# Graph attention, layer norm, then a top-2 mixture-of-experts feed-forward

A Trainium2 kernel in raw Bass, and a series of changes to it. Each change is traced through the code, then its result is given.

The kernel builds step tables that pair edge tiles with destination-node tiles, projects the nodes into `z_table`, runs the attention edge phase, then normalises and routes tokens and applies the experts. In `edge_phase` the loop runs over blocks of `SB` = 32 steps: Pool gathers rows, the vector engine builds one-hot matrices, scores, maxima and weighted rows `y`, the scalar engine applies `Exp` and copies turned tiles, and the tensor engine turns one-hots and sums `y` into `out_ps`. The vector engine moves those sums into `K["acc"]` when the node tile changes and at each block's end. The expert phase pipelines gather, transposes, two matrix products, `Gelu` and an accumulating scatter over `ST_` slot tiles. Engines are ordered by hand-counted semaphores, and most double-buffered tiles are indexed by `u`.

## The inputs

The reference program's inputs, by name, type and shape:

~~~text
x: float32 [6250, 256]
src: int32 [100000]
dst: int32 [100000]
L0_gnn_W: float32 [4, 256, 64]
L0_gnn_att: float32 [4, 128]
L0_ffn_gamma: float32 [256]
L0_ffn_beta: float32 [256]
L0_ffn_Wr: float32 [256, 8]
L0_ffn_br: float32 [8]
L0_ffn_W1: float32 [8, 256, 512]
L0_ffn_b1: float32 [8, 512]
L0_ffn_W2: float32 [8, 512, 256]
L0_ffn_b2: float32 [8, 256]
~~~

## The kernel

This version passes the check below. Parts that the changes do not touch are left out, as marked.

~~~python
from contextlib import ExitStack
import concourse.bass as bass
from concourse import mybir
P = 128
F32 = mybir.dt.float32
I32 = mybir.dt.int32
ALU = mybir.AluOpType
ACT = mybir.ActivationFunctionType
AX_X = mybir.AxisListType.X
DVE_ONLY = (mybir.EngineType.DVE,)
PE_ONLY = (mybir.EngineType.PE,)
WHY_IN_RANGE = "the table is clamped on the chip to the buffer's range"
N_NODES, N_EDGES = 6250, 100000
D = 256
HEADS, HD = 4, 64
HB = HD + 1
ROW = HEADS * HB + HEADS
E, TOPK, HID = 8, 2, 512
NT = -(-N_NODES // P) + 1
NP = NT * P
PAD_ROW = (NT - 1) * P
ET = -(-N_EDGES // P)
PAD_DST = 8191
SB = 32
NB = -(-(ET + NT - 2) // SB)
NB += NB % 2
STEPS = NB * SB
SJ = -(-(STEPS + 1) // P)
SP = SJ * P
ST_ = TOPK * N_NODES // P + E + 1
ST_ += ST_ % 2
SLOTS = ST_ * P
BIG = 1e30
EPS = 1e-5
SLOPE, NEG = 0.01, -1000.0
class Chain:
    def __init__(self, eng, sem, base=0):
        self.eng, self.sem, self.base, self.n = eng, sem, base, 0
    def __call__(self, ins):
        self.n += 1
        ins.then_inc(self.sem, 1)
        self.eng.wait_ge(self.sem, self.base + self.n)
class Mem:
    def __init__(self, nc, ctx):
        self.nc, self.ctx = nc, ctx
    def sb(self, name, shape, dt=F32):
        return self.ctx.enter_context(self.nc.sbuf_tensor(name, shape, dt))
    def ps(self, name, shape):
        return self.ctx.enter_context(self.nc.psum_tensor(name, shape, F32))
    def sem(self, name):
        return self.ctx.enter_context(self.nc.semaphore(name))
    def sems(self, name, n):
        return [self.sem(f"{name}{i}") for i in range(n)]
# ... lines 54 to 59 left out
        def _(pool):
            link = Chain(pool, made)
            link(nc.gpsimd.memset(K["ident"][:], 0.0))
            link(nc.gpsimd.affine_select(out=K["ident"][:], in_=K["ident"][:], compare_op=ALU.not_equal, fill=1.0,
                                         base=0, pattern=[[-1, P]], channel_multiplier=1))
            link(nc.gpsimd.iota(K["iota_row"][:], pattern=[[1, P]], base=0, channel_multiplier=0,
                                allow_small_or_imprecise_dtypes=True))
            link(nc.gpsimd.iota(K["iota_col"][:], pattern=[[0, 1]], base=0, channel_multiplier=1,
                                allow_small_or_imprecise_dtypes=True))
            link(nc.gpsimd.memset(K["ones"][:], 1.0))
            link(nc.gpsimd.memset(K["eps"][:], EPS))
def step_table_phase(nc, K, dram, src, dst):
    CH = ET // 2
    with ExitStack() as ctx:
# ... lines 74 to 102 left out
        def _(sp):
            for j, col in ((0, 0), (1, P - 1)):
                sp.dma_start(ends[0:1, j, :], dst[:, col:col + 1].rearrange("e o -> o e")).then_inc(in_s, 16)
            sp.wait_ge(in_s, 32)
            lp = (N_EDGES - 1) % P
            sp.dma_start(ends[0:1, 1, ET - 1:ET], dst[ET - 1:ET, lp:lp + 1]).then_inc(in_s, 16)
            sp.wait_ge(e_done, 1)
            sp.dma_start(e_dram[1:1 + SP].rearrange("(j p) -> p j", p=P), e_int[:]).then_inc(tbl_out, 16)
            for at in (0, SP + 1):
                sp.dma_start(e_dram[at:at + 1].rearrange("(a b) -> a b", b=1), last_tile[:]).then_inc(tbl_out, 16)
            sp.dma_start(n_dram[0:SP].rearrange("(j p) -> p j", p=P), n_int[:]).then_inc(tbl_out, 16)
            sp.wait_ge(tbl_out, 64)
            for o in range(2):
                sp.dma_start(idx[:, o * 2, :], e_dram[2 * o:2 * o + SP].rearrange("(j p) -> p j", p=P)
                             ).then_inc(idx_in, 16)
            sp.dma_start(K["step_node"][:], n_dram[0:STEPS + SB].rearrange("(a s) -> a s", a=1)).then_inc(idx_in, 16)
            sp.wait_ge(flags_done, 1)
            for o in range(2):
                sp.dma_start(flag_dram[o].rearrange("(j p) i -> p j i", p=P), same[:, o]).then_inc(flags_out, 16)
            sp.wait_ge(flags_out, 32)
            for o, name in enumerate(("reset_fwd", "reset_bwd")):
                for h in range(HEADS):
                    sp.dma_start(K[name][h * SB:(h + 1) * SB],
                                 flag_dram[o, 0:STEPS].rearrange("(b k) i -> k b i", k=SB)).then_inc(rep_in, 16)
            sp.wait_ge(rep_in, 16 * 2 * HEADS)
            sp.wait_ge(idx_in, 48)
        @block.gpsimd
        def _(pool):
            nc.gpsimd.iota(iota_e[:], pattern=[[1, ET]], base=0, channel_multiplier=0,
                           allow_small_or_imprecise_dtypes=True).then_inc(pool_c, 1)
            nc.gpsimd.iota(s_col[:], pattern=[[P, SJ]], base=0, channel_multiplier=1,
                           allow_small_or_imprecise_dtypes=True).then_inc(pool_c, 1)
            nc.gpsimd.memset(last_tile[:], ET - 1).then_inc(pool_c, 1)
            pool.wait_ge(idx_in, 48)
            pool.wait_ge(e_done, 1)
            for j in range(SJ):
                for o in (0, 2):
                    nc.gpsimd.indirect_dma_start(
                        out=rows[:, o, j, :], out_offset=None, in_=dst,
                        in_offset=bass.IndirectOffsetOnAxis(ap=idx[:, o, j:j + 1], axis=0)).then_inc(rows_in, 16)
                for out, table in ((rows[:, 1, j, :], dst), (srow[:, j, :], src)):
                    nc.gpsimd.indirect_dma_start(
                        out=out, out_offset=None, in_=table,
                        in_offset=bass.IndirectOffsetOnAxis(ap=e_int[:, j:j + 1], axis=0)).then_inc(rows_in, 16)
        @block.tensor
        def _(pe):
            pe.wait_ge(row_done, 1)
            for a in range(2):
                for c in range(2):
                    mm = nc.tensor.matmul(pb[:, 2 * a + c, 0:CH], K["ones"][0:1, :], row[0:1, a, c * CH:(c + 1) * CH],
                                          start=True, stop=True)
            mm.then_inc(bc_done, 1)
            pe.wait_ge(flags_done, 1)
            for n in range(2 * SJ):
                if n >= 2:
                    pe.wait_ge(copied, n - 1)
                source = (locf, srcf)[n % 2]
                nc.tensor.transpose(pt[:, n % 2, 0:P], source[:, n // 2, :], K["ident"][:]).then_inc(turned, 1)
# ... lines 161 to 204 left out
def chain_table_phase(nc, K):
    with ExitStack() as ctx:
# ... lines 207 to 212 left out
        def _(pe):
            pe.wait_ge(first_done, 1)
            nc.tensor.matmul(pf[:, 0:NB], K["ones"][0:1, :], first[:], start=True, stop=True).then_inc(f_bc, 1)
        @block.vector
        def _(dve):
            v = nc.vector
            link = Chain(dve, dch)
            v.tensor_copy(first[:], K["loc_dst"][0:1, 0:STEPS].rearrange("a (b k) -> a b k", k=SB)[:, :, 0]
                          ).then_inc(first_done, 1)
            for o, name in enumerate(("reset_fwd", "reset_bwd")):
                link(v.tensor_reduce(K["whole"][:, o, :], K[name][:], AX_X, ALU.min))
            link(v.tensor_scalar(K["goes_on"][:], K["reset_fwd"][0:1, :, 0], 0.0, None, ALU.is_equal))
            dve.wait_ge(f_bc, 1)
            link(v.tensor_scalar(K["first_node"][:], pf[:, 0:NB], K["iota_col"][:, 0:1], None, ALU.is_equal))
# ... lines 227 to 240 left out
def node_phase(nc, K, dram, x, W, att):
    ZC = HEADS * HD
    CHUNKS = 5
    TC = NT // CHUNKS
    with ExitStack() as ctx:
# ... lines 246 to 262 left out
        def _(sp):
            for c in range(CHUNKS):
                sp.dma_start(xr[:, c * TC:(c + 1) * TC, :],
                             x[c * TC * P:(c + 1) * TC * P, :].rearrange("(t p) d -> p t d", p=P)
                             ).then_inc(x_in[c], 16)
                if c == 0:
                    for h in range(HEADS):
                        sp.dma_start(w_in[:, :, h, :], W[h].rearrange("(k p) f -> p k f", p=P)).then_inc(w_s, 16)
                    sp.dma_start(att_in[:], att.rearrange("(a h) c -> a (h c)", a=1)).then_inc(w_s, 16)
            with sp.Fori(0, NT // 2) as i:
                for u in range(2):
                    sp.wait_ge(z_copied, i * 2 + (u + 1))
                    sp.dma_start(dram["z_table"][bass.ds((i * 2 + u) * P, P), :], zrow[:, u, :]
                                 ).then_inc(z_out[u], 16)
            for u in range(2):
                sp.wait_ge(z_out[u], 16 * (NT // 2))
        @block.tensor
        def _(pe):
            pe.sem_inc(xn_free, 2)
            pe.wait_ge(w_s, 16 * (HEADS + 1))
            pe.wait_ge(K["setup"], 1)
            nc.tensor.matmul(a_ps[:], K["ones"][0:1, :], att_in[:], start=True, stop=True).then_inc(att_bc, 1)
            pe.wait_ge(w_ready, 1)
            with pe.Fori(0, NT // 2) as i:
                for u in range(2):
                    pe.wait_ge(xn_done, i * 2 + (u + 1))
                    for k in range(2):
                        mm = nc.tensor.transpose(t_ps[:, u, k * P:(k + 1) * P], xn[:, u, k * P:(k + 1) * P],
                                                 K["ident"][:])
                    mm.then_inc(xt_done, 1)
                    pe.wait_ge(xt_copied, i * 2 + (u + 1))
                    pe.wait_ge(z_free, i * 2 + (u + 1))
                    for k in range(2):
                        mm = nc.tensor.matmul(z_ps[:, u, 0:ZC + 2 * HEADS], xT[:, u, k, :], w_all[:, k, :],
                                              start=(k == 0), stop=(k == 1))
                    mm.then_inc(z_done, 1)
        @block.scalar
        def _(act):
            act.wait_ge(var_ready, 1)
            nc.scalar.activation(rstd[:], rstd[:], ACT.Sqrt, bias=K["eps"][:, 0:1]).then_inc(std_ready, 1)
            with act.Fori(0, NT // 2) as i:
                for u in range(2):
                    act.wait_ge(xt_done, i * 2 + (u + 1))
                    act.wait_ge(z_free, i * 2 + (u + 1))
                    nc.scalar.copy(xT[:, u].rearrange("p k n -> p (k n)"), t_ps[:, u, 0:2 * P]).then_inc(xt_copied, 1)
        @block.vector
        def _(dve):
# ... lines 310 to 331 left out
            def normalise(t, u, count):
                dve.wait_ge(xt_done, count) if count is not None else None
                v.tensor_scalar(xn[:, u], xr[:, bass.ds(t, 1), :].rearrange("p a c -> p (a c)"),
                                mean[:, bass.ds(t, 1)], rstd[:, bass.ds(t, 1)],
# ... lines 336 to 340 left out
            def take_rows(t, u, i):
                dve.wait_ge(z_done, t + 1)
                if i is not None:
                    dve.wait_ge(z_out[u], i * 16)
                v.tensor_copy(zrow[:, u, 0:HEADS * HB].rearrange("p (h f) -> p h f", h=HEADS)[:, :, 0:HD],
                              z_ps[:, u, 0:ZC].rearrange("p (h f) -> p h f", h=HEADS)).then_inc(zch, 1)
                v.tensor_copy(zrow[:, u, HEADS * HB:], z_ps[:, u, ZC:ZC + HEADS]).then_inc(zch, 1)
                v.tensor_copy(K["ed"][:, bass.ds(t, 1), :].rearrange("p a h -> p (a h)"),
                              z_ps[:, u, ZC + HEADS:ZC + 2 * HEADS]).then_inc(z_free, 1)
                dve.wait_ge(zch, t * 2 + 2)
                dve.sem_inc(z_copied, 1)
            for u in range(2):
                take_rows(u, u, None)
# ... lines 354 to 361 left out
def lasting(nc, ctx):
    m = Mem(nc, ctx)
    return {
        "ident": m.sb("ident", [P, P]), "iota_row": m.sb("iota_row", [P, P]), "iota_col": m.sb("iota_col", [P, 1]),
        "ones": m.sb("ones", [P, P]), "eps": m.sb("eps", [P, 1]), "setup": m.sem("setup"),
        "acc": m.sb("acc", [P, NT, HEADS * HB]),
    }
def graph_tables(nc, ctx):
    m = Mem(nc, ctx)
    return {
        "step_node": m.sb("step_node", [1, STEPS + SB], I32),
        "loc_dst": m.sb("loc_dst", [P, SP]),
        "src_idx": m.sb("src_idx", [P, SP], I32),
        "reset_fwd": m.sb("reset_fwd", [P, NB, P]),
        "reset_bwd": m.sb("reset_bwd", [P, NB, P]),
        "whole": m.sb("whole", [P, 2, NB]),
        "goes_on": m.sb("goes_on", [1, NB]), "first_node": m.sb("first_node", [P, NB]),
        "ed": m.sb("ed", [P, NT, HEADS]),
    }
# ... lines 381 to 388 left out
def edge_phase(nc, K, dram):
    G4 = SB // 4
    S8 = SB // 8
    HK = HEADS * (SB + 1)
    Y = 4
    with ExitStack() as ctx:
# ... lines 395 to 405 left out
        mx4, dl4, g4 = m.sb("mx4", [1, HEADS]), m.sb("dl4", [1, HEADS]), m.sb("g4", [1, HEADS])
        node_scale = m.sb("node_scale", [P, HEADS])
        whole_now = m.sb("whole_now", [P, 2])
        wt = m.sb("weights", [P, 2, HEADS, SB])
        y = m.sb("weighted", [P, Y, HEADS * HB])
        t_ps, ed_ps, e_ps = m.ps("oh_ps", [P, 2, 512]), m.ps("ed_ps", [P, 512]), m.ps("e_ps", [P, 512])
        small, out_ps = m.ps("small_ps", [P, 512]), m.ps("out_ps", [P, 2, 512])
        gath, rows_free, idx_c = m.sems("gathered", 2), m.sem("rows_free"), m.sem("idx_copied")
        issuing = m.sem("edge_gathers_issuing")
        oh_built, oh_free, oht_ps, oht_sb, oht_free = (m.sem("oh_built"), m.sem("oh_free"), m.sem("oht_ps"),
                                                       m.sem("oht_sb"), m.sem("oht_free"))
        ed_done, dch = m.sem("ed_done"), m.sem("dve_edge")
        sc_ready, sc_turned, ends_ready, ends_turned = (m.sem("sc_ready"), m.sem("sc_turned"), m.sem("ends_ready"),
                                                        m.sem("ends_turned"))
        chain_ready, init_done, dl_ready, g_done, enter_ready = (m.sem("chain_ready"), m.sem("init_done"), m.sem("dl_ready"),
                                                    m.sem("g_done"), m.sem("enter_ready"))
        gm_ready, gm_bc, x_ready, x_turned, w_done = (m.sem("gm_ready"), m.sem("gm_bc"), m.sem("x_ready"),
                                                      m.sem("x_turned"), m.sem("w_done"))
        y_ready, mm_done, acc_done = m.sem("y_ready"), m.sem("mm_done"), m.sem("acc_done")
        sums_ok = m.sem("sums_ok")
        block = ctx.enter_context(nc.Block())
        def heads(ap):
            return ap.rearrange("a (h k) -> a h k", h=HEADS)
        @block.gpsimd
        def _(pool):
            pool.sem_inc(rows_free, 2)
            with pool.Fori(0, NB // 2) as i:
                for u in range(2):
                    pool.wait_ge(rows_free, i * 2 + (u + 1))
                    nc.gpsimd.tensor_copy(idx[:, u], K["src_idx"][:, bass.ds(i * (2 * SB) + u * SB, SB)]
                                          ).then_inc(idx_c, 1)
                    pool.wait_ge(idx_c, i * 2 + (u + 1))
                    pool.sem_inc(issuing, 1)
                    for k in range(SB):
                        nc.gpsimd.indirect_dma_start(
                            out=rows[:, u, k, :], out_offset=None, in_=dram["z_table"],
                            in_offset=bass.IndirectOffsetOnAxis(ap=idx[:, u, k:k + 1], axis=0)
                        ).then_inc(gath[u], 16)
        @block.tensor
        def _(pe):
            ident = K["ident"][:]
            pe.sem_inc(oht_free, 2)
            pe.sem_inc(oh_free, 2)
            def turn_group(b, u, g):
                pe.wait_ge(oh_built, b * S8 + (g // 2 + 1))
                for q in range(4):
                    mm = nc.tensor.transpose(t_ps[:, g % 2, q * P:(q + 1) * P], onehot[:, u, g * 4 + q, :], ident)
                mm.then_inc(oht_ps, 1)
            def dst_scores(b, g, node):
                pe.wait_ge(oht_sb, b * G4 + (g + 1))
                for q in range(4):
                    k = g * 4 + q
                    mm = nc.tensor.matmul(ed_ps[:, k * HEADS:(k + 1) * HEADS], onehot_t[:, g % 2, q, :],
                                          K["ed"][:, bass.ds(node[k % 8], 1), :].rearrange("p a h -> p (a h)"),
                                          start=True, stop=True)
                mm.then_inc(ed_done, 1)
            def nodes_of(b, g):
                return nc.values_load_multi_w_load_instructions(
                    K["step_node"][0:1, bass.ds(b * SB + g * 4, 8)], engines=PE_ONLY, min_val=0,
                    max_val=NT - 1, skip_runtime_bounds_check_because=WHY_IN_RANGE)[1]
            pe.sem_inc(mm_done, Y)
            node = None
            for g in range(G4):
                turn_group(0, 0, g)
                if g % 2 == 0:
                    node = nodes_of(0, g)
                dst_scores(0, g, node)
            with pe.Fori(0, NB // 2) as i:
                for u in range(2):
                    b = i * 2 + u
# ... lines 476 to 493 left out
                    for g in range(G4):
                        for q in range(4):
                            k = g * 4 + q
                            pe.wait_ge(y_ready, b * SB + (k + 1))
                            if k:
                                pe.wait_ge(sums_ok, b * SB + k)
                            nc.tensor.matmul(out_ps[:, u, 0:HEADS * HB], onehot[:, u, k, :], y[:, k % Y],
                                             start=(k == 0), stop=True, skip_group_check=True).then_inc(mm_done, 1)
                        if g:
                            dst_scores(b + 1, g - 1, node)
                        if g % 2 == 0:
                            node = nodes_of(b + 1, g)
                        turn_group(b + 1, 1 - u, g)
                    dst_scores(b + 1, G4 - 1, node)
        @block.scalar
        def _(act):
            def copy_turned(b, groups):
                for g in groups:
                    act.wait_ge(oht_ps, b * G4 + (g + 1))
                    act.wait_ge(ed_done, b * G4 + (g - 1)) if not isinstance(b, int) else (
                        act.wait_ge(ed_done, g - 1) if g >= 2 else None)
                    nc.scalar.copy(onehot_t[:, g % 2].rearrange("p q n -> p (q n)"), t_ps[:, g % 2, :]
                                   ).then_inc(oht_sb, 1)
            copy_turned(0, range(G4))
            with act.Fori(0, NB // 2) as i:
                for u in range(2):
                    b = i * 2 + u
                    act.wait_ge(dl_ready, b + 1)
                    nc.scalar.activation(g4[:], dl4[:], ACT.Exp).then_inc(g_done, 1)
                    act.wait_ge(x_turned, b + 1)
                    nc.scalar.activation(wt[:, u].rearrange("p h k -> p (h k)"), e_ps[:, 0:P], ACT.Exp
                                         ).then_inc(w_done, 1)
                    copy_turned(b + 1, range(G4))
        @block.vector
        def _(dve):
            v = nc.vector
            PER = 26
            def build_onehots(b, u, groups):
                for g in groups:
                    loc = K["loc_dst"][:, bass.ds(b * SB + g * 8, 8)]
                    v.tensor_tensor(onehot[:, u, g * 8:(g + 1) * 8, :],
                                    loc.unsqueeze(2).broadcast_to([P, 8, P]),
                                    K["iota_row"][:].unsqueeze(1).broadcast_to([P, 8, P]),
                                    ALU.is_equal).then_inc(oh_built, 1)
            start = Chain(dve, dch)
            start(v.memset(ends[:], -BIG))
            dve.sem_inc(acc_done, 1)
            build_onehots(0, 0, range(S8))
            with dve.Fori(0, NB // 2) as i:
                for u in range(2):
                    b = i * 2 + u
                    link = Chain(dve, dch, i * (2 * PER) + (u * PER + 1))
                    link(v.tensor_copy(whole_now[:], K["whole"][:, :, bass.ds(b, 1)].rearrange("p o b -> p (o b)")))
                    dve.wait_ge(ed_done, b * G4 + G4)
                    dve.wait_ge(gath[u], i * (16 * SB) + 16 * SB)
                    es = rows[:, u, :, HEADS * HB:ROW].rearrange("p k h -> p h k")
                    link(v.tensor_tensor(sc2[:], ed_ps[:, 0:P].rearrange("p (k h) -> p h k", h=HEADS), es, ALU.add))
                    link(v.scalar_tensor_tensor(out=sc[:], in0=sc2[:], scalar=SLOPE, in1=sc2[:], op0=ALU.mult,
                                                op1=ALU.max))
                    link(v.tensor_scalar(sc2[:], sc[:], 0.0, NEG, ALU.is_equal, ALU.mult))
                    v.tensor_tensor(sc[:], sc[:], sc2[:], ALU.add).then_inc(sc_ready, 1)
                    dve.wait_ge(sc_turned, b + 1)
                    rf = K["reset_fwd"][:, bass.ds(b, 1), :].rearrange("p a i -> p (a i)")
                    rb = K["reset_bwd"][:, bass.ds(b, 1), :].rearrange("p a i -> p (a i)")
                    v.tensor_tensor_scan(fwd[:], rf, e_ps[:, 0:P], -BIG, ALU.add, ALU.max).then_inc(ends_ready, 1)
                    v.tensor_tensor_scan(bwd[:, ::-1], rb, e_ps[:, 0:P][:, ::-1],
                                         -BIG, ALU.add, ALU.max).then_inc(ends_ready, 1)
                    dve.wait_ge(ends_turned, b + 1)
                    for o in range(2):
                        link(v.tensor_copy(
                            ends[0:1, o].rearrange("a x (h k) -> a (x h) k", h=HEADS)[:, :, 1 - o:1 - o + SB],
                            small[0:1, 2 * o * P:(2 * o + 2) * P].rearrange("a (x k) -> a x k", k=SB)))
                    v.tensor_tensor_scan(chain[0:1, 0], ends[0:1, 0, 1], ends[0:1, 0, 0], -BIG, ALU.add, ALU.max
                                         ).then_inc(chain_ready, 1)
                    v.tensor_tensor_scan(chain[0:1, 1, ::-1], ends[0:1, 1, 1, ::-1], ends[0:1, 1, 0, ::-1], -BIG,
                                         ALU.add, ALU.max).then_inc(chain_ready, 1)
                    dve.wait_ge(chain_ready, b * 2 + 2)
                    for o in range(2):
                        v.tensor_copy(heads(enter[0:1, o]), heads(chain[0:1, o])[:, :, o:o + SB]
                                      ).then_inc(enter_ready, 1)
                    carry = heads(ends[0:1, 0, 0])[:, :, 0]
                    link(v.tensor_tensor(mx4[:], carry, heads(chain[0:1, 1])[:, :, 0], ALU.max))
                    link(v.tensor_tensor(dl4[:], carry, mx4[:], ALU.subtract))
                    v.tensor_scalar(dl4[:], dl4[:], K["goes_on"][:, bass.ds(b, 1)], None, ALU.mult
                                    ).then_inc(dl_ready, 1)
                    link(v.tensor_copy(carry, heads(chain[0:1, 0])[:, :, SB]))
                    dve.wait_ge(init_done, b + 1)
                    link(v.tensor_copy(init[:], small[:, 0:2]))
                    v.tensor_tensor_scan(fwd[:], rf, e_ps[:, 0:P], init[:, 0:1], ALU.add, ALU.max).then_inc(dch, 1)
                    link.n += 1
                    link(v.tensor_tensor_scan(bwd[:, ::-1], rb, e_ps[:, 0:P][:, ::-1], init[:, 1:2], ALU.add, ALU.max))
                    dve.wait_ge(g_done, b + 1)
                    v.tensor_scalar(g4[:], g4[:], 1.0, None, ALU.subtract).then_inc(gm_ready, 1)
                    link(v.tensor_tensor(top[:], fwd[:], bwd[:], ALU.max))
                    v.tensor_tensor(top[:], e_ps[:, 0:P], top[:], ALU.subtract).then_inc(x_ready, 1)
                    dve.wait_ge(gm_bc, b + 1)
                    link(v.tensor_scalar(node_scale[:], small[:, 0:HEADS], K["first_node"][:, bass.ds(b, 1)], 1.0,
                                         ALU.mult, ALU.add))
                    dve.wait_ge(w_done, b + 1)
                    for k in range(SB + 1):
                        if k < SB:
                            dve.wait_ge(mm_done, b * SB + (k + 1))
                            v.tensor_tensor(y[:, k % Y].rearrange("p (h f) -> p h f", h=HEADS),
                                            rows[:, u, k, 0:HEADS * HB].rearrange("p (h f) -> p h f", h=HEADS),
                                            wt[:, u, :, k:k + 1].broadcast_to([P, HEADS, HB]), ALU.mult
                                            ).then_inc(y_ready, 1)
                        j = k - 1
                        if j >= 0 and j % 8 == 0 or k == 0:
                            first = max(j, 0)
                            if k == 0 or j:
                                _, nodes = nc.values_load_multi_w_load_instructions(
                                    K["step_node"][0:1, bass.ds(b * SB + first, 9)], engines=DVE_ONLY, min_val=0,
                                    max_val=NT - 1, skip_runtime_bounds_check_because=WHY_IN_RANGE)
                        sums = K["acc"][:, bass.ds(nodes[max(j, 0) % 8], 1), :]
                        flat = sums.rearrange("p a f -> p (a f)")
                        if k == 0:
                            dve.wait_ge(acc_done, b + 1)
                            link(v.tensor_tensor(sums.rearrange("p a (h f) -> p (a h) f", h=HEADS),
                                                 sums.rearrange("p a (h f) -> p (a h) f", h=HEADS),
                                                 node_scale[:].unsqueeze(2).broadcast_to([P, HEADS, HB]), ALU.mult))
                        elif k < SB:
                            with dve.If(nodes[j % 8] != nodes[j % 8 + 1]):
                                dve.wait_ge(mm_done, b * SB + (j + 1 + Y))
                                v.tensor_tensor(flat, out_ps[:, u, 0:HEADS * HB], flat, ALU.add)
                                dve.drain()
                                v.memset(out_ps[:, u, 0:HEADS * HB], 0.0)
                                dve.drain().then_inc(sums_ok, 1)
                            with dve.Else():
                                dve.sem_inc(sums_ok, 1)
                        else:
                            dve.wait_ge(mm_done, b * SB + (SB + Y))
                            v.tensor_tensor(flat, out_ps[:, u, 0:HEADS * HB], flat, ALU.add).then_inc(acc_done, 1)
                            dve.sem_inc(sums_ok, 1)
                            dve.sem_inc(rows_free, 1)
                        if k % 8 == 0 and k < SB:
                            build_onehots(b + 1, 1 - u, range(k // 8, k // 8 + 1))
                    while link.n < PER:
                        link.n += 1
                        dve.sem_inc(dch, 1)
            dve.wait_ge(acc_done, NB + 1)
def token_phase(nc, K, M, dram, x, gamma, beta, Wr, br, W1, b1, W2, b2, out):
    CHUNKS = 10
    TC = NT // CHUNKS
    NR = NT * E
    KT = TOPK * NT
    acc, table = K["acc"], dram["slot_table"]
    with ExitStack() as ctx:
        m = Mem(nc, ctx)
        xin = m.sb("x_chunk", [P, 2, TC, D])
        stats, mean, rstd, tmp = (m.sb("stats2", [P, NT, 6]), m.sb("mean2", [P, NT]), m.sb("rstd2", [P, NT]),
                                  m.sb("ln_tmp2", [P, NT]))
        den, den2 = m.sb("den", [P, NT, HEADS]), m.sb("den2", [P, NT, HEADS])
        att = m.sb("att_out", [P, 2, D])
        gam, bet, br_b = m.sb("gamma_b", [P, D]), m.sb("beta_b", [P, D]), m.sb("br_b", [P, E])
        wr = m.sb("wr", [P, 2, E])
        xT = m.sb("xT2", [P, 2, 2, P])
        lg, lg2 = m.sb("logits", [P, NT, E]), m.sb("logits2", [P, NT, E])
        iota_e, valid = m.sb("iota_expert", [P, E]), m.sb("valid", [P, NT])
# ... lines 652 to 677 left out
        def tile(t):
            return acc[:, bass.ds(t, 1), 0:D].rearrange("p a f -> p (a f)")
        @block.sync
        def _(sp):
# ... lines 682 to 684 left out
            for o, a in ((gam, gamma), (bet, beta), (br_b, br)):
                sp.dma_start(o[:], a.rearrange("(o d) -> o d", o=1).broadcast_to([P, a.shape[0]])
                             ).then_inc(small_in, 16)
            sp.dma_start(wr[:], Wr.rearrange("(k p) e -> p k e", p=P)).then_inc(small_in, 16)
# ... lines 689 to 695 left out
            for c in range(CHUNKS):
                sp.wait_ge(x_used, (c + 1) * TC)
                sp.dma_start(out[c * TC * P:(c + 1) * TC * P, :].rearrange("(t p) d -> p t d", p=P),
                             acc[:, c * TC:(c + 1) * TC, 0:D]).then_inc(x1_out, 16)
            with sp.Fori(0, NT // 2) as i:
                for u in range(2):
# ... lines 702 to 708 left out
        def _(pool):
# ... lines 710 to 713 left out
            link(g.memset(blank[:, :, 1], 0))
            pool.sem_inc(made, 1)
            link(g.iota(iota_e[:], pattern=[[1, E]], base=0, channel_multiplier=0, **kw))
            link(g.iota(tok_f[:], pattern=[[P, NT]], base=0, channel_multiplier=1, **kw))
# ... lines 718 to 722 left out
            link(g.affine_select(out=before[:], in_=K["ones"][:], compare_op=ALU.is_gt, fill=0.0, base=0,
                                 pattern=[[1, P]], channel_multiplier=-1))
            pool.sem_inc(made, 1)
            pool.wait_ge(pay_done, 1)
            pool.wait_ge(blank_out, 16)
# ... lines 728 to 747 left out
        def _(pe):
            pe.wait_ge(small_in, 64)
            with pe.Fori(0, NT // 2) as i:
                for u in range(2):
                    pe.wait_ge(norm_c, i * 2 + (u + 1))
                    for k in range(2):
                        mm = nc.tensor.transpose(t_ps[:, u, k * P:(k + 1) * P], M["xn_now"][:, u, k * P:(k + 1) * P],
                                                 K["ident"][:])
                    mm.then_inc(xt_done, 1)
                    pe.wait_ge(xt_cp, i * 2 + (u + 1))
                    pe.wait_ge(l_free, i * 2 + (u + 1))
                    for k in range(2):
                        mm = nc.tensor.matmul(l_ps[:, u, 0:E], xT[:, u, k, :], wr[:, k, :], start=(k == 0),
                                              stop=(k == 1))
                    mm.then_inc(l_done, 1)
            pe.wait_ge(oh_done, 1)
            pe.wait_ge(made, 2)
            for k in range(TOPK):
                rhs = oh[:, k].rearrange("p t e -> p (t e)")
                nc.tensor.matmul(r_ps[:, k, 0:NR], before[:], rhs, start=True, stop=True)
                mm = nc.tensor.matmul(r_ps[:, 2 + k, 0:NR], K["ones"][:], rhs, start=True, stop=True)
            mm.then_inc(r_done, 1)
        @block.scalar
        def _(act):
            for k in range(2):
                act.dma_start(M["w1"][:, k].rearrange("p (e h) -> p e h", e=E),
                              W1[:, k * P:(k + 1) * P, :].rearrange("e p h -> p e h")).then_inc(w_in, 16)
            for k in range(4):
                act.dma_start(M["w2"][:, k].rearrange("p (e h) -> p e h", e=E),
                              W2[:, k * P:(k + 1) * P, :].rearrange("e p h -> p e h")).then_inc(w_in, 16)
            act.dma_start(M["b1"][:], b1.rearrange("(o e) h -> o (e h)", o=1).broadcast_to([P, E * HID])
                          ).then_inc(w_in, 16)
            act.dma_start(M["b2"][:], b2.rearrange("(o e) h -> o (e h)", o=1).broadcast_to([P, E * D])
                          ).then_inc(w_in, 16)
            for n in range(2):
                act.wait_ge(var_ready, n + 1)
                nc.scalar.activation(rstd[:], rstd[:], ACT.Sqrt, bias=K["eps"][:, 0:1]).then_inc(std_ready, 1)
            with act.Fori(0, NT // 2) as i:
                for u in range(2):
                    act.wait_ge(xt_done, i * 2 + (u + 1))
                    act.wait_ge(l_free, i * 2 + (u + 1))
                    nc.scalar.copy(xT[:, u].rearrange("p k n -> p (k n)"), t_ps[:, u, 0:2 * P]).then_inc(xt_cp, 1)
            act.wait_ge(ex_in, 1)
            nc.scalar.activation(wgt[:, 1, :], wgt[:, 1, :], ACT.Exp).then_inc(ex_out, 1)
            act.wait_ge(w_in, 16 * 8)
        @block.vector
        def _(dve):
# ... lines 795 to 801 left out
            for c in range(CHUNKS):
                dve.wait_ge(x_in[c % 2], 16 * (c // 2 + 1))
                with dve.Fori(0, TC) as i:
                    t = i + c * TC
                    a = acc[:, bass.ds(t, 1), :].rearrange("p a (h f) -> p (a h) f", h=HEADS)
                    v.tensor_tensor(att[:, 0].rearrange("p (h f) -> p h f", h=HEADS), a[:, :, 0:HD],
                                    den[:, bass.ds(t, 1), :].rearrange("p a h -> p (a h)").unsqueeze(2)
                                    .broadcast_to([P, HEADS, HD]), ALU.mult).then_inc(ach, 1)
                    dve.wait_ge(ach, t + 1)
                    v.tensor_tensor(tile(t), att[:, 0], xin[:, c % 2, bass.ds(i, 1), :].rearrange("p a d -> p (a d)"),
# ... lines 812 to 833 left out
            def take_logits(t, u):
                dve.wait_ge(l_done, t + 1)
                v.tensor_tensor(lg[:, bass.ds(t, 1), :].rearrange("p a e -> p (a e)"), l_ps[:, u, 0:E], br_b[:],
                                ALU.add).then_inc(l_free, 1)
# ... lines 838 to 904 left out
def expert_phase(nc, K, M, dram, out):
    table = dram["slot_table"]
    with ExitStack() as ctx:
# ... lines 908 to 927 left out
        def _(sp):
            sp.dma_start(raw[:].rearrange("t p c -> t (p c)"),
                         table[0:(ST_ + 2) * P, :].rearrange("(t p) c -> t (p c)", p=P)).then_inc(raw_in, 16)
        @block.gpsimd
        def _(pool):
            g = nc.gpsimd
            def gather(t, u, n):
                g.tensor_copy(g_idx[:, u:u + 1], tok[:, bass.ds(t, 1)]).then_inc(ic, 1)
                pool.wait_ge(ic, n + 1)
                pool.sem_inc(issuing, 1)
                g.indirect_dma_start(out=xg[:, u], out_offset=None, in_=dram["xn"],
                                     in_offset=bass.IndirectOffsetOnAxis(ap=g_idx[:, u:u + 1], axis=0)
# ... lines 940 to 943 left out
            def pair(i):
                for u in range(2):
                    pool.wait_ge(xt_done, i * 2 + (u + 1))
                    gather(i * 2 + (u + 2), u, i * 4 + (2 * u + 2))
                    pool.wait_ge(ysb_done, i * 2 + (u + 1))
                    if u or not isinstance(i, int):
                        pool.wait_ge(scat, i * 32 + 16 * u)
                    pool.sem_inc(y_free, 1)
                    g.tensor_copy(s_idx[:, u:u + 1], tok[:, bass.ds(i * 2 + u, 1)]).then_inc(ic, 1)
                    pool.wait_ge(ic, i * 4 + (2 * u + 4))
                    pool.sem_inc(issuing, 1)
                    g.indirect_dma_start(out=out, in_=ysb[:, u], in_offset=None, compute_op=ALU.add,
                                         out_offset=bass.IndirectOffsetOnAxis(ap=s_idx[:, u:u + 1], axis=0)
# ... lines 957 to 964 left out
        def _(pe):
# ... lines 966 to 994 left out
            def experts(t, n):
                return nc.values_load_multi_w_load_instructions(
                    M["tile_expert"][0:1, bass.ds(t, n)], engines=PE_ONLY, min_val=0, max_val=E - 1,
                    skip_runtime_bounds_check_because=WHY_IN_RANGE)[1]
            turn_x(0, 0, None)
            up(0, 0, experts(0, 1)[0])
            turn_x(1, 0, 1)
            with pe.Fori(0, ST_ // 2) as i:
                ex = experts(i * 2, 3)
                for u in range(2):
                    t = i * 2 + u
                    turn_h(u, t)
                    pe.wait_ge(hb_done, t + 1)
                    up(1 - u, t + 1, ex[u + 1])
                    turn_x(u, i + 1, t + 2)
                    pe.wait_ge(y_ps_free, t + 1)
                    down(u, t, ex[u])
        @block.scalar
        def _(act):
            def copy_x(u, t):
                act.wait_ge(xt_done, t + 1)
                nc.scalar.copy(xT[:, u].rearrange("p k n -> p (k n)"), x_ps[:, 0, 0:2 * P]).then_inc(xt_cp, 1)
            copy_x(0, 0)
            copy_x(1, 1)
            with act.Fori(0, ST_ // 2) as i:
                for u in range(2):
                    t = i * 2 + u
                    act.wait_ge(hb_done, t + 2)
                    nc.scalar.activation(hg[:, u], hb[:, u], ACT.Gelu).then_inc(hg_done, 1)
                    copy_x(u, t + 2)
        @block.vector
        def _(dve):
            v = nc.vector
            link = Chain(dve, dch)
            dve.sem_inc(y_free, 1)
            dve.sem_inc(y_ps_free, 2)
            dve.sem_inc(hb_done, 1)
            dve.wait_ge(raw_in, 16)
            link(v.tensor_copy(M["slot_w"][0:ST_ + 2, :], raw[:, :, 1].bitcast(F32)))
            v.tensor_copy(rawf[:], raw[:, :, 0]).then_inc(rawf_done, 1)
            dve.wait_ge(s_t, 1)
            link(v.tensor_copy(tok[:], s_ps[:, 0:ST_ + 2]))
            link(v.tensor_copy(wgt[:], s_ps[:, P:P + ST_ + 2]))
            dve.sem_inc(ready, 1)
            dve.wait_ge(M["weights_in"], 16 * 8)
            def experts(t, n):
                return nc.values_load_multi_w_load_instructions(
                    M["tile_expert"][0:1, bass.ds(t, n)], engines=DVE_ONLY, min_val=0, max_val=E - 1,
                    skip_runtime_bounds_check_because=WHY_IN_RANGE)[1]
            def bias_h(u, t, e):
                dve.wait_ge(h_done, t + 1)
                v.tensor_tensor(hb[:, u], h_ps[:, u, :], M["b1"][:, bass.ds(e * HID, HID)], ALU.add
                                ).then_inc(hb_done, 1)
            bias_h(0, 0, experts(0, 1)[0])
            with dve.Fori(0, ST_ // 2) as i:
                ex = experts(i * 2, 3)
                for u in range(2):
                    t = i * 2 + u
                    dve.wait_ge(ht_done, t + 1)
                    v.tensor_copy(hT[:, u].rearrange("p k n -> p (k n)"), t_ps[:, u, :]).then_inc(ht_cp, 1)
                    bias_h(1 - u, t + 1, ex[u + 1])
                    dve.wait_ge(y_done, t + 1)
                    dve.wait_ge(y_free, t + 1)
                    v.tensor_tensor(ysb[:, u], y_ps[:, u, 0:D], M["b2"][:, bass.ds(ex[u] * D, D)], ALU.add
                                    ).then_inc(y_ps_free, 1)
                    dve.wait_ge(y_ps_free, t + 3)
                    v.tensor_scalar(ysb[:, u], ysb[:, u], wgt[:, bass.ds(t, 1)], None, ALU.mult).then_inc(ysb_done, 1)
def build(nc, x, src, dst, W, att, gamma, beta, Wr, br, W1, b1, W2, b2, out):
    def scratch(name, shape, dt):
        return nc.dram_tensor(name, shape, dt, kind="Internal").ap()
    dram = {
        "z_table": scratch("z_table", (NP, ROW), F32), "xn": scratch("xn_rows", (NP, D), F32),
        "step_edge_tile": scratch("step_edge_tile", (SP + 2,), I32),
        "step_node_tile": scratch("step_node_tile", (SP,), I32), "flags": scratch("step_flags", (2, SP, P), F32),
        "slot_table": scratch("slot_table", ((ST_ + 2 + 2 * TOPK) * P, 2), I32),
    }
    with ExitStack() as ctx:
        K = lasting(nc, ctx)
        constants_phase(nc, K)
        with ExitStack() as graph:
            K.update(graph_tables(nc, graph))
# ... lines 1076 to 1079 left out
        M = expert_buffers(nc, ctx)
        token_phase(nc, K, M, dram, x, gamma, beta, Wr, br, W1, b1, W2, b2, out)
        expert_phase(nc, K, M, dram, out)
def kernel(x, src, dst, L0_gnn_W, L0_gnn_att, L0_ffn_gamma, L0_ffn_beta, L0_ffn_Wr, L0_ffn_br, L0_ffn_W1,
# ... lines 1084 to 1100 left out
    args = [nc.dram_tensor(name, a.shape, mybir.dt.from_np(a.dtype), kind="ExternalInput").ap()
            for name, a in arrays.items()]
    out = nc.dram_tensor("out", (NP, D), F32, kind="ExternalOutput").ap()
# ... lines 1104 to 1107 left out
~~~

## The check

Each version is built for the chip and then run in the instruction-level simulator with its race detector on. The run must end, and the outputs must be finite and agree with the reference within bounds. A version can fail by a data race (a PSUM bank conflict among them), a semaphore race, a deadlock, NaN or inf, wrong values, a read of memory that it has not written, or a refusal by the build. The simulator fills memory that was never written with NaN and refuses most reads of bytes that still belong to an earlier tile.

## Change 1, to the kernel above

~~~diff
--- before.py
+++ after.py
@@ -1019,16 +1019,14 @@
             with act.Fori(0, ST_ // 2) as i:
                 for u in range(2):
                     t = i * 2 + u
-                    act.wait_ge(hb_done, t + 2)
+                    act.wait_ge(hb_done, t + 1)
                     nc.scalar.activation(hg[:, u], hb[:, u], ACT.Gelu).then_inc(hg_done, 1)
                     copy_x(u, t + 2)
         @block.vector
         def _(dve):
             v = nc.vector
             link = Chain(dve, dch)
-            dve.sem_inc(y_free, 1)
             dve.sem_inc(y_ps_free, 2)
-            dve.sem_inc(hb_done, 1)
             dve.wait_ge(raw_in, 16)
             link(v.tensor_copy(M["slot_w"][0:ST_ + 2, :], raw[:, :, 1].bitcast(F32)))
             v.tensor_copy(rawf[:], raw[:, :, 0]).then_inc(rawf_done, 1)
@@ -1054,7 +1052,7 @@
                     v.tensor_copy(hT[:, u].rearrange("p k n -> p (k n)"), t_ps[:, u, :]).then_inc(ht_cp, 1)
                     bias_h(1 - u, t + 1, ex[u + 1])
                     dve.wait_ge(y_done, t + 1)
-                    dve.wait_ge(y_free, t + 1)
+                    dve.wait_ge(y_free, t)
                     v.tensor_tensor(ysb[:, u], y_ps[:, u, 0:D], M["b2"][:, bass.ds(ex[u] * D, D)], ALU.add
                                     ).then_inc(y_ps_free, 1)
                     dve.wait_ge(y_ps_free, t + 3)
~~~

The change removes the vector engine's opening increments of `y_free` and `hb_done` and lowers by one the scalar engine's wait on `hb_done` and the vector engine's wait on `y_free`. Two things are to be checked: whether the tensor engine's unedited `pe.wait_ge(hb_done, t + 1)` can always be met before `up`, and whether `ysb[:, u]` is rewritten only after the scatter that reads it has finished.

In the printed code `bias_h` alone now raises `hb_done`, once a tile, so it reads t + 1 after `bias_h` of tile t. The scalar engine's lowered wait admits the same state as in the version it starts from. The tensor engine's `pe.wait_ge(hb_done, t + 1)` becomes stricter: it asks for `bias_h` of tile t instead of t − 1. That instruction waits on `h_done` for `up` of tile t, and stands behind a wait on `ht_done` for `turn_h` of tile t − 1. Both calls come earlier in the tensor engine's program, and `bias_h(0, 0, ...)` precedes the loop. The vector queue's waits before that, for tile t − 2, rest on `down` of that tile and on Pool's steps up to t − 3, which are earlier too. The wait needs nothing issued after it.

`y_free` loses one increment and its wait one count, so the vector engine still needs t of Pool's `pool.sem_inc(y_free, 1)`. The t-th, in Pool's step t − 1, follows `pool.wait_ge(scat, i * 32 + 16 * u)`, which is 16(t − 1). At 16 a DMA, scatters 0 to t − 2 have landed. Scatter t − 2 is the last reader of `ysb[:, u]` before tile t rewrites it.

Verdict: it passes the check.

Result: the version passed the check.

## Change 2, to the kernel above

~~~diff
--- before.py
+++ after.py
@@ -422,7 +422,7 @@
         gm_ready, gm_bc, x_ready, x_turned, w_done = (m.sem("gm_ready"), m.sem("gm_bc"), m.sem("x_ready"),
                                                       m.sem("x_turned"), m.sem("w_done"))
         y_ready, mm_done, acc_done = m.sem("y_ready"), m.sem("mm_done"), m.sem("acc_done")
-        sums_ok = m.sem("sums_ok")
+        sums_ok, moved = m.sem("sums_ok"), m.sem("sums_moved")
         block = ctx.enter_context(nc.Block())
         def heads(ap):
             return ap.rearrange("a (h k) -> a h k", h=HEADS)
@@ -614,10 +614,8 @@
                         elif k < SB:
                             with dve.If(nodes[j % 8] != nodes[j % 8 + 1]):
                                 dve.wait_ge(mm_done, b * SB + (j + 1 + Y))
-                                v.tensor_tensor(flat, out_ps[:, u, 0:HEADS * HB], flat, ALU.add)
-                                dve.drain()
-                                v.memset(out_ps[:, u, 0:HEADS * HB], 0.0)
-                                dve.drain().then_inc(sums_ok, 1)
+                                v.tensor_tensor(flat, out_ps[:, u, 0:HEADS * HB], flat, ALU.add).then_inc(moved, 1)
+                                v.memset(out_ps[:, u, 0:HEADS * HB], 0.0).then_inc(sums_ok, 1)
                             with dve.Else():
                                 dve.sem_inc(sums_ok, 1)
                         else:
~~~

The change removes both drains from the `dve.If` branch, attaches increments of a new semaphore `moved` and of `sums_ok` to the add and the memset, and adds no wait on `moved`. Two things are to be checked: whether the memset of `out_ps` is ordered after the add's read of it, and whether every later access to the `flat` row of `K["acc"]` is ordered after that add's write.

The add in the branch reads `out_ps[:, u, 0:HEADS * HB]`, 260 columns, and raises `moved` when it completes. The next vector instruction is the memset, which writes the same 260 columns. Between them stands no drain and no wait; the preceding `dve.wait_ge(mm_done, b * SB + (j + 1 + Y))` covers matmuls, not the add, which comes after it. Both instructions sit on one queue, which fixes their issue order. The Trainium skill's VectorE page says that the flush after each operation is not a data-visibility fence, and that a following instruction which is not held starts earlier. The memset has no input, no printed vector instruction writes PSUM from another quadrant, and the add has no pointer scalar that would hold it. So the memset may write `out_ps` with the add's read of it still open, an unordered write after read at the first node change inside a block.

For the `flat` row, `moved` counts the add's completion, and no line waits on it. Every later access to `K["acc"]` comes after this memset in program order, so the conflict on `out_ps` is met first.

Verdict: it fails with a data race.

Result: the version failed with a data race.

~~~text
RaceCondition: Single-core race (core 0)
WRITE(out_ps) without proper synchronization with prior op READ(out_ps) which is DVE instruction #383, but this WRITE is only synchronized with DVE instructions through #381.
Prior Instruction I-3132 : DVE TensorTensor out=[dt.float32@acc_set:R[DVE_tmp_3137][[13000, 128], [1, 260]]] in=[dt.float32@out_ps_set:[[1024, 128], [1, 260]], dt.float32@acc_set:R[DVE_tmp_3137][[13000, 128], [1, 260]]] op=AluOpType.add  update:S[sums_moved]++1
Current Instruction I-3139 : DVE Memset out=[dt.float32@out_ps_set:[[1024, 128], [1, 260]]] mode=Const constant=0  update:S[sums_ok]++1
~~~

## Change 3, to the kernel above

~~~diff
--- before.py
+++ after.py
@@ -592,45 +592,35 @@
                     dve.wait_ge(w_done, b + 1)
                     for k in range(SB + 1):
                         if k < SB:
-                            dve.wait_ge(mm_done, b * SB + (k + 1))
-                            v.tensor_tensor(y[:, k % Y].rearrange("p (h f) -> p h f", h=HEADS),
+                            v.tensor_tensor(y[:, k % 2].rearrange("p (h f) -> p h f", h=HEADS),
                                             rows[:, u, k, 0:HEADS * HB].rearrange("p (h f) -> p h f", h=HEADS),
                                             wt[:, u, :, k:k + 1].broadcast_to([P, HEADS, HB]), ALU.mult
                                             ).then_inc(y_ready, 1)
-                        j = k - 1
-                        if j >= 0 and j % 8 == 0 or k == 0:
-                            first = max(j, 0)
-                            if k == 0 or j:
-                                _, nodes = nc.values_load_multi_w_load_instructions(
-                                    K["step_node"][0:1, bass.ds(b * SB + first, 9)], engines=DVE_ONLY, min_val=0,
-                                    max_val=NT - 1, skip_runtime_bounds_check_because=WHY_IN_RANGE)
-                        sums = K["acc"][:, bass.ds(nodes[max(j, 0) % 8], 1), :]
-                        flat = sums.rearrange("p a f -> p (a f)")
+                        if k % 8 == 0 and k < SB:
+                            nodes_before = nodes if k else None
+                            _, nodes = nc.values_load_multi_w_load_instructions(
+                                K["step_node"][0:1, bass.ds(b * SB + k, 8)], engines=DVE_ONLY, min_val=0,
+                                max_val=NT - 1, skip_runtime_bounds_check_because=WHY_IN_RANGE)
                         if k == 0:
-                            dve.wait_ge(acc_done, b + 1)
-                            link(v.tensor_tensor(sums.rearrange("p a (h f) -> p (a h) f", h=HEADS),
-                                                 sums.rearrange("p a (h f) -> p (a h) f", h=HEADS),
-                                                 node_scale[:].unsqueeze(2).broadcast_to([P, HEADS, HB]), ALU.mult))
-                        elif k < SB:
-                            with dve.If(nodes[j % 8] != nodes[j % 8 + 1]):
-                                dve.wait_ge(mm_done, b * SB + (j + 1 + Y))
-                                v.tensor_tensor(flat, out_ps[:, u, 0:HEADS * HB], flat, ALU.add)
-                                dve.drain()
-                                v.memset(out_ps[:, u, 0:HEADS * HB], 0.0)
-                                dve.drain().then_inc(sums_ok, 1)
-                            with dve.Else():
-                                dve.sem_inc(sums_ok, 1)
+                            dve.wait_ge(acc_done, b * SB)
+                            a = K["acc"][:, bass.ds(nodes[0], 1), :].rearrange("p a (h f) -> p (a h) f", h=HEADS)
+                            link(v.tensor_tensor(a, a, node_scale[:].unsqueeze(2).broadcast_to([P, HEADS, HB]),
+                                                 ALU.mult))
                         else:
-                            dve.wait_ge(mm_done, b * SB + (SB + Y))
-                            v.tensor_tensor(flat, out_ps[:, u, 0:HEADS * HB], flat, ALU.add).then_inc(acc_done, 1)
-                            dve.sem_inc(sums_ok, 1)
+                            j = k - 1
+                            node = (nodes_before if k % 8 == 0 and k < SB else nodes)[j % 8]
+                            dve.wait_ge(mm_done, b * SB + k)
+                            if j:
+                                dve.wait_ge(acc_done, b * SB + j)
+                            a = K["acc"][:, bass.ds(node, 1), :].rearrange("p a f -> p (a f)")
+                            v.tensor_tensor(a, out_ps[:, j % 2, 0:HEADS * HB], a, ALU.add).then_inc(acc_done, 1)
+                        if k == SB - 1:
+                            dve.wait_ge(y_ready, b * SB + SB)
                             dve.sem_inc(rows_free, 1)
-                        if k % 8 == 0 and k < SB:
-                            build_onehots(b + 1, 1 - u, range(k // 8, k // 8 + 1))
                     while link.n < PER:
                         link.n += 1
                         dve.sem_inc(dch, 1)
-            dve.wait_ge(acc_done, NB + 1)
+            dve.wait_ge(acc_done, STEPS)
 def token_phase(nc, K, M, dram, x, gamma, beta, Wr, br, W1, b1, W2, b2, out):
     CHUNKS = 10
     TC = NT // CHUNKS
~~~

The change rewrites the vector engine's per-step loop to add `out_ps` into `K["acc"]` at every step, alternate two `y` slots, and drop the `sums_ok` increments and in-loop `build_onehots` call. Two things are to be checked: whether every count of `sums_ok` and `oh_built` that the tensor engine awaits is still produced, and whether both engines use the same slots of `y` and `out_ps`.

All three printed places that raised `sums_ok` are deleted, while the tensor engine still runs `pe.wait_ge(sums_ok, b * SB + k)` for k ≥ 1. In block 0 it stops before matmul 1. `oh_built` stays at 4 from the opening build, and `turn_group` for block 1 needs 5. `mm_done` ends at `Y` + 1 = 5, so the vector engine would stop at k = 6, where it waits for 6. That deadlock lies ahead, but earlier steps come first.

The tensor engine reads `y[:, k % Y]` and writes `out_ps[:, u, ...]`; the vector engine writes `y[:, k % 2]` and reads `out_ps[:, j % 2, ...]`. At k = 1 the wait `mm_done` ≥ 1 is met by `pe.sem_inc(mm_done, Y)` alone, so even the read of slot 0 is tied to no matmul. At k = 2 the wait for 2 is met too, and `acc_done` ≥ 1 holds from its opening increment. The add with j = 1 would read `out_ps[:, 1, ...]`, and in block 0 the matmuls address slot 0 alone. By this step, before any stall, the vector engine has read `out_ps` bytes that were never written.

Verdict: it reads memory that it has not written, or goes out of bounds.

Result: the version read memory that it had not written, or went out of bounds.

~~~text
RuntimeError: Attempt to read data for psum tensor out_ps (id: 11) accessed memory that's uninitialized
~~~
